# Graph aggregation layer, then masked multi-head attention, both with residuals

A Trainium2 kernel in Tile, and a series of changes to it. Each change is traced through the code, then its result is given.

The 64 batches are handled as `NG` = 32 groups of two. A first loop runs `layer0` for each group and leaves the residual and the hidden activations in DRAM, and a second loop, with some steps before and after it, forms queries, keys, scores, values, attention and the output projection. Each 2×2 block product uses seven partial products (`project`), with a further level inside (`project2`) from group 2 on, outside `layer0`. Work is issued by hand: generators yield one step at a time, `tick()` advances a clock, `after` enters work for a later tick, and `bank`/`give` share out eight PSUM banks. Sums of the denominators and of their reciprocals are kept in `stats`, and if one exceeds `BOUND` the whole result is computed again by `general_path`.

## The inputs

The reference program's inputs, by name, type and shape:

~~~text
x: float32 [64, 256, 512]
adj: float32 [256, 256]
L0_gnn_weight: float32 [512, 512]
L0_gnn_bias: float32 [512]
L1_gnn_Wq: float32 [512, 512]
L1_gnn_bq: float32 [512]
L1_gnn_Wk: float32 [512, 512]
L1_gnn_bk: float32 [512]
L1_gnn_Wv: float32 [512, 512]
L1_gnn_bv: float32 [512]
L1_gnn_Wo: float32 [512, 512]
L1_gnn_bo: float32 [512]
~~~

## The kernel

This version passes the check below.

~~~python
from contextlib import ExitStack
import concourse.bass as bass
import concourse.tile as tile
from concourse import mybir
from concourse.masks import make_identity
from concourse._compat import with_exitstack
F32 = mybir.dt.float32
I32 = mybir.dt.int32
AF = mybir.ActivationFunctionType
ALU = mybir.AluOpType
AX = mybir.AxisListType
P = 128
EPS = 1e-5
SCALE = 1.0 / 8.0
MASKED = -1000000000.0
BOUND = 1.0e22
def load_weight(nc, pool, w, name):
    t = pool.tile([P, w.shape[0] // P, w.shape[1]], F32, name=name)
    nc.sync.dma_start(t, w.rearrange("(c p) o -> p c o", p=P))
    return t
def load_row(queue, pool, b, name):
    t = pool.tile([P, b.shape[0]], F32, name=name)
    queue.dma_start(t, bass.AP(tensor=b.tensor, offset=b.offset, ap=[[0, P], [1, b.shape[0]]]))
    return t
def load_column(nc, pool, b, name):
    t = pool.tile([P, b.shape[0] // P], F32, name=name)
    nc.sync.dma_start(t, b.rearrange("(c p) -> p c", p=P))
    return t
def moments(nc, pool, mv, t, src, name):
    st = pool.tile([P, nc.vector.BN_STATS_DIM], F32, tag="st", name=f"st_{name}_{t}")
    nc.vector.bn_stats(st, src)
    nc.vector.bn_aggr(mv[:, t, :], st)
def norm_scales(nc, pool, mhalf, mv, name):
    n = mv.shape[1]
    rs = pool.tile([P, n], F32, tag="rs", name=f"rs_{name}")
    nb = pool.tile([P, n], F32, tag="nb", name=f"nb_{name}")
    nc.vector.tensor_scalar(rs, mv[:, :, 1], EPS, None, op0=ALU.add)
    nc.vector.tensor_scalar(nb, mv[:, :, 0], -1.0, None, op0=ALU.mult)
    nc.gpsimd.tensor_tensor(rs, rs, mhalf[:, :n], op=ALU.pow)
    nc.gpsimd.tensor_tensor(nb, nb, rs, op=ALU.mult)
    return rs, nb
def general_path(tc, x, adj, w0, b0, wq, bq, wk, bk, wv, bv, wo, bo, out):
    nc = tc.nc
    B, N, D = x.shape
    H, HD = 8, D // 8
    DC, NT, HP = D // P, N // P, H // 2
    with ExitStack() as ctx:
        const = ctx.enter_context(tc.tile_pool(name="g_const", bufs=1))
        act = ctx.enter_context(tc.tile_pool(name="g_act", bufs=1))
        att = ctx.enter_context(tc.tile_pool(name="g_att", bufs=2))
        small = ctx.enter_context(tc.tile_pool(name="g_small", bufs=2))
        psum = ctx.enter_context(tc.tile_pool(name="g_psum", bufs=1, space=bass.MemoryType.PSUM))
        adj_sb = const.tile([P, NT, N], F32, name="g_adj")
        nc.sync.dma_start(adj_sb, adj.rearrange("(t p) m -> p t m", p=P))
        w0_sb = load_weight(nc, const, w0, "g_w0")
        wq_sb = load_weight(nc, const, wq, "g_wq")
        wk_sb = load_weight(nc, const, wk, "g_wk")
        wv_sb = load_weight(nc, const, wv, "g_wv")
        wo_sb = load_weight(nc, const, wo, "g_wo")
        b0_r = load_row(nc.sync, const, b0, "g_b0")
        bv_r = load_row(nc.sync, const, bv, "g_bv")
        bo_r = load_row(nc.sync, const, bo, "g_bo")
        bq_c = load_column(nc, const, bq, "g_bq")
        bk_c = load_column(nc, const, bk, "g_bk")
        ident = const.tile([P, P], F32, name="g_ident")
        make_identity(nc, ident)
        mhalf = const.tile([P, NT], F32, name="g_mhalf")
        nc.vector.memset(mhalf, -0.5)
        adjT = const.tile([P, NT, N], F32, name="g_adjT")
        pa = psum.tile([P, NT, N], F32, tag="mm", name="g_pa", bufs=2)
        for k in range(NT):
            for t in range(NT):
                nc.tensor.transpose(pa[:, k, t * P:(t + 1) * P], adj_sb[:, t, k * P:(k + 1) * P], ident)
        nc.vector.tensor_copy(adjT, pa)
        mask = const.tile([P, NT, N], F32, name="g_mask")
        nc.vector.tensor_scalar(mask, adj_sb, -1.0, 1.0, op0=ALU.mult, op1=ALU.add)
        nc.vector.tensor_scalar(mask, mask, MASKED, None, op0=ALU.mult)
        mask_b = mask.rearrange("p t m -> p (t m)")[:, None, :].to_broadcast([P, 2, NT * N])
        def body(i):
            xt = act.tile([P, NT, D], F32, name="g_xt")
            nc.sync.dma_start(xt, x[bass.ds(i, 1)].rearrange("b (t p) d -> p (b t) d", p=P))
            mv = small.tile([P, NT, 2], F32, name="g_mv0")
            for t in range(NT):
                moments(nc, small, mv, t, xt[:, t, :], "g0")
            rs, nb = norm_scales(nc, small, mhalf, mv, "g0")
            h = act.tile([P, NT, D], F32, name="g_h")
            for t in range(NT):
                nc.scalar.activation(h[:, t, :], xt[:, t, :], AF.Relu, bias=nb[:, t:t + 1], scale=rs[:, t:t + 1])
            nc.gpsimd.tensor_tensor(xt, xt, b0_r[:, None, :].to_broadcast([P, NT, D]), op=ALU.add)
            yT = act.tile([P, DC, N], F32, name="g_yT")
            for d in range(DC):
                ps = psum.tile([P, N], F32, tag="mm", name=f"g_py{d}", bufs=2)
                for k in range(NT):
                    nc.tensor.matmul(ps, h[:, k, d * P:(d + 1) * P], adjT[:, k, :],
                                     start=(k == 0), stop=(k == NT - 1))
                nc.scalar.copy(yT[:, d, :], ps)
            x1 = act.tile([P, NT, D], F32, name="g_x1")
            mv = small.tile([P, NT, 2], F32, name="g_mv1")
            for t in range(NT):
                ps = psum.tile([P, D], F32, tag="mm", name=f"g_pw{t}", bufs=2)
                for d in range(DC):
                    nc.tensor.matmul(ps, yT[:, d, t * P:(t + 1) * P], w0_sb[:, d, :],
                                     start=(d == 0), stop=(d == DC - 1))
                nc.vector.tensor_tensor(x1[:, t, :], ps, xt[:, t, :], op=ALU.add)
                moments(nc, small, mv, t, x1[:, t, :], "g1")
            rs, nb = norm_scales(nc, small, mhalf, mv, "g1")
            h1T = act.tile([P, DC, N], F32, name="g_h1T")
            for t in range(NT):
                h1 = act.tile([P, D], F32, name="g_h1")
                nc.scalar.activation(h1, x1[:, t, :], AF.Relu, bias=nb[:, t:t + 1], scale=rs[:, t:t + 1])
                ps = psum.tile([P, DC, P], F32, tag="mm", name=f"g_ph{t}", bufs=2)
                for d in range(DC):
                    nc.tensor.transpose(ps[:, d, :], h1[:, d * P:(d + 1) * P], ident)
                nc.vector.tensor_copy(h1T[:, :, t * P:(t + 1) * P], ps)
            nc.gpsimd.tensor_tensor(x1, x1, bo_r[:, None, :].to_broadcast([P, NT, D]), op=ALU.add)
            qk = []
            for w, bias, n in ((wq_sb, bq_c, "q"), (wk_sb, bk_c, "k")):
                o = act.tile([P, HP, N], F32, name=f"g_{n}T")
                for m in range(HP):
                    ps = psum.tile([P, N], F32, tag="mm", name=f"g_p{n}{m}", bufs=2)
                    for d in range(DC):
                        nc.tensor.matmul(ps, w[:, d, m * P:(m + 1) * P], h1T[:, d, :],
                                         start=(d == 0), stop=(d == DC - 1))
                    nc.scalar.activation(o[:, m, :], ps, AF.Identity, bias=bias[:, m:m + 1])
                qk.append(o)
            v = act.tile([P, NT, D], F32, name="g_v")
            for t in range(NT):
                ps = psum.tile([P, D], F32, tag="mm", name=f"g_pv{t}", bufs=2)
                for d in range(DC):
                    nc.tensor.matmul(ps, h1T[:, d, t * P:(t + 1) * P], wv_sb[:, d, :],
                                     start=(d == 0), stop=(d == DC - 1))
                nc.vector.tensor_tensor(v[:, t, :], ps, bv_r, op=ALU.add)
            oT = act.tile([P, HP, N], F32, name="g_oT")
            for hp in range(HP):
                ps = psum.tile([P, 2, NT * N], F32, tag="sc", name=f"g_sc{hp}")
                for t in range(NT):
                    for j in range(2):
                        nc.tensor.matmul(ps[:, j, t * N:(t + 1) * N],
                                         qk[0][j * HD:(j + 1) * HD, hp, t * P:(t + 1) * P],
                                         qk[1][j * HD:(j + 1) * HD, hp, :], start=True, stop=True)
                a = att.tile([P, 2 * NT, N], F32, tag="a", name=f"g_a{hp}")
                nc.vector.scalar_tensor_tensor(a.rearrange("p (j t) m -> p j (t m)", j=2), ps, SCALE, mask_b,
                                               op0=ALU.mult, op1=ALU.add)
                nmax = small.tile([P, 2 * NT], F32, name="g_nmax")
                nc.vector.tensor_reduce(nmax, a, AX.X, ALU.max, negate=True)
                den = small.tile([P, 2 * NT], F32, name="g_den")
                for i4 in range(2 * NT):
                    nc.scalar.activation(a[:, i4, :], a[:, i4, :], AF.Exp, bias=nmax[:, i4:i4 + 1],
                                         accum_out=den[:, i4:i4 + 1])
                rden = small.tile([P, 2 * NT], F32, name="g_rden")
                nc.vector.reciprocal(rden, den)
                for i4 in range(2 * NT):
                    nc.gpsimd.tensor_scalar(a[:, i4, :], a[:, i4, :], rden[:, i4:i4 + 1], None, op0=ALU.mult)
                po = psum.tile([P, N], F32, tag="po", name=f"g_po{hp}")
                aT = att.tile([P, 2, NT, N], F32, tag="aT", name=f"g_aT{hp}")
                for j in range(2):
                    ps = psum.tile([P, NT, N], F32, tag="mm", name=f"g_tr{hp}{j}", bufs=2)
                    for k in range(NT):
                        for t in range(NT):
                            nc.tensor.transpose(ps[:, k, t * P:(t + 1) * P],
                                                a[:, j * NT + t, k * P:(k + 1) * P], ident)
                    nc.scalar.copy(aT[:, j], ps)
                    for k in range(NT):
                        nc.tensor.matmul(po[j * HD:(j + 1) * HD, :], v[:, k, (2 * hp + j) * HD:(2 * hp + j + 1) * HD],
                                         aT[:, j, k, :], start=(k == 0), stop=(k == NT - 1))
                nc.vector.tensor_copy(oT[:, hp, :], po)
            for t in range(NT):
                ps = psum.tile([P, D], F32, tag="mm", name=f"g_pp{t}", bufs=2)
                for c in range(HP):
                    nc.tensor.matmul(ps, oT[:, c, t * P:(t + 1) * P], wo_sb[:, c, :],
                                     start=(c == 0), stop=(c == HP - 1))
                nc.vector.tensor_tensor(x1[:, t, :], ps, x1[:, t, :], op=ALU.add)
            nc.sync.dma_start(out[bass.ds(i, 1)].rearrange("b (t p) d -> p (b t) d", p=P), x1)
        with tc.For_i(0, B, 1) as i:
            body(i)
@with_exitstack
def kernel_body(
    ctx: ExitStack,
    tc: tile.TileContext,
    x: bass.AP,
    adj: bass.AP,
    w0: bass.AP,
    b0: bass.AP,
    wq: bass.AP,
    bq: bass.AP,
    wk: bass.AP,
    bk: bass.AP,
    wv: bass.AP,
    bv: bass.AP,
    wo: bass.AP,
    bo: bass.AP,
    out: bass.AP,
):
    nc = tc.nc
    B, N, D = x.shape
    H, HD = 8, D // 8
    DC = D // P
    NT = N // P
    GB = 2
    T = GB * NT
    GN = GB * N
    NG = B // GB
    HQ = 2
    HF = D // 2
    assert (N, D, HD, GN) == (256, 512, 64, 512)
    keep = ctx.enter_context(tc.tile_pool(name="keep", bufs=1))
    stats = keep.tile([P, 2, NG * HQ], F32, name="stats")
    flag = keep.tile([1, 1], I32, name="flag")
    main = ExitStack()
    const = main.enter_context(tc.tile_pool(name="const", bufs=1))
    dram = main.enter_context(tc.tile_pool(name="between", bufs=1, space=bass.MemoryType.DRAM))
    xpool = main.enter_context(tc.tile_pool(name="x", bufs=4))
    act = main.enter_context(tc.tile_pool(name="act", bufs=1))
    tmp = main.enter_context(tc.tile_pool(name="tmp", bufs=3))
    small = main.enter_context(tc.tile_pool(name="small", bufs=4))
    psum = main.enter_context(tc.tile_pool(name="psum", bufs=1, space=bass.MemoryType.PSUM))
    main.enter_context(tc.manual_schedule())
    free_banks, bank_of = list(range(8)), {}
    def bank(shape, name):
        i = free_banks.pop(0)
        t = psum.tile(shape, F32, tag=f"bank{i}", name=name)
        bank_of[id(t)] = (i, t)
        return t
    def give(t):
        free_banks.append(bank_of.pop(id(t))[0])
    clock, later, entered = [0], [], [0]
    def after(delay, fn, *args):
        entered[0] += 1
        later.append((clock[0] + delay, entered[0], fn, args))
    def tick():
        clock[0] += 1
        due = sorted((e for e in later if e[0] <= clock[0]), key=lambda e: e[:2])
        later[:] = [e for e in later if e[0] > clock[0]]
        for _, _, fn, args in due:
            fn(*args)
    X, H0, Q, K, V, OT = {}, {}, {}, {}, {}, {}
    NI = P // 32
    def by_block(dram_k, i):
        return dram_k.rearrange("(i t b) d -> i b t d", i=NI, t=NT)[i]
    def blocks_of(xt, i, k):
        return xt[32 * i:32 * i + 32, k * NT:(k + 1) * NT, :]
    def load(g):
        X[g] = xpool.tile([P, T, D], F32, tag="x", name=f"x_{g}")
        for k in range(GB):
            for i in range(NI):
                nc.sync.dma_start(blocks_of(X[g], i, k), by_block(x[g * GB + k], i))
    def quarter(xt, i, k):
        return xt[:, k * NT:(k + 1) * NT, i * HF:(i + 1) * HF]
    X1 = [dram.tile([GB, N, D], F32, name=f"residual_{g}") for g in range(NG)]
    HT = [dram.tile([P, DC, NI, GB, N // NI], F32, name=f"hidden_{g}") for g in range(NG)]
    load(0)
    adj_r = tmp.tile([P, NT, N], F32, tag="u", name="adj_r")
    for i in range(NI):
        nc.scalar.dma_start(adj_r[32 * i:32 * i + 32], by_block(adj, i))
    b0_r = load_row(nc.scalar, const, b0, "b0_r")
    w0_sb = load_weight(nc, const, w0, "w0_sb")
    ident = const.tile([P, P], F32, name="ident")
    make_identity(nc, ident)
    mhalf = const.tile([P, T], F32, name="mhalf")
    nc.vector.memset(mhalf, -0.5)
    ones = const.tile([P, HD], F32, name="ones")
    nc.vector.memset(ones, 1.0)
    adjT = const.tile([P, NT, N], F32, name="adjT")
    def turn_adjacency():
        adj_p = tmp.tile([P, NT, N], F32, tag="u", name="adj_p")
        for u in range(NT):
            nc.vector.tensor_copy(adj_p[:, u, :].rearrange("p (t i b) -> p i t b", i=NI, t=NT),
                                  adj_r[:, u, :].rearrange("p (i t b) -> p i t b", i=NI, t=NT))
        pa = bank([P, NT, N], "pa")
        for t in range(NT):
            for u in range(NT):
                nc.tensor.transpose(pa[:, t, u * P:(u + 1) * P],
                                    adj_p[:, u, t * P:(t + 1) * P], ident)
        nc.vector.tensor_copy(adjT, pa)
        give(pa)
    maskT = const.tile([P, NT, N], F32, name="maskT")
    maskT_f = maskT.rearrange("p k n -> p (k n)")
    top = const.tile([P, N], F32, name="top")
    top_b = top[:, None, :].to_broadcast([P, 2 * NT, N])
    def masks():
        adj_sb = tmp.tile([P, NT, N], F32, tag="u", name="adj_sb")
        nc.sync.dma_start(adj_sb, adj.rearrange("(t p) m -> p t m", p=P))
        yield
        pm = bank([P, NT, N], "pm")
        for k in range(NT):
            for t in range(NT):
                nc.tensor.transpose(pm[:, k, t * P:(t + 1) * P], adj_sb[:, t, k * P:(k + 1) * P], ident)
        nc.vector.tensor_scalar(maskT, pm, -1.0, 1.0, op0=ALU.mult, op1=ALU.add)
        give(pm)
        yield
        nc.vector.tensor_scalar(maskT, maskT, MASKED, None, op0=ALU.mult)
        yield
        nc.vector.tensor_scalar(adj_sb, adj_sb, -1.0, 1.0, op0=ALU.mult, op1=ALU.add)
        yield
        nc.vector.tensor_scalar(adj_sb, adj_sb, MASKED, None, op0=ALU.mult)
        yield
        rowmax = small.tile([P, NT], F32, tag="rowmax", name="rowmax", bufs=1)
        nc.vector.tensor_reduce(rowmax, adj_sb, AX.X, ALU.max)
        spread = tmp.tile([P, NT, P], F32, tag="u", name="spread")
        nc.vector.tensor_copy(spread, rowmax[:, :, None].to_broadcast([P, NT, P]))
        yield
        pt = bank([P, N], "pt")
        for t in range(NT):
            nc.tensor.transpose(pt[:, t * P:(t + 1) * P], spread[:, t, :], ident)
        nc.vector.tensor_copy(top, pt)
        give(pt)
    L1 = {}
    def load_layer1(n):
        w, bias = {"q": (wq, bq), "k": (wk, bk), "v": (wv, bv), "o": (wo, bo)}[n]
        if n in "qk":
            L1[n] = load_weight(nc, const, w, f"w{n}_sb"), load_column(nc, const, bias, f"b{n}_c")
        elif n == "v":
            L1[n] = load_weight(nc, const, w, "wv_sb"), None
        else:
            bv_c = const.tile([P, DC], F32, name="bv_c")
            wo_sb = const.tile([P, DC, D], F32, name="wo_sb")
            wo_v = w.rearrange("(q h f r) o -> h r q f o", q=HQ, h=4, f=2)
            bv_v = bv.rearrange("(q h f r) -> h r q f", q=HQ, h=4, f=2)
            for h in range(4):
                for q in range(HQ):
                    nc.sync.dma_start(wo_sb[32 * h:32 * h + 32, 2 * q:2 * q + 2, :], wo_v[h, :, q])
                    nc.sync.dma_start(bv_c[32 * h:32 * h + 32, 2 * q:2 * q + 2], bv_v[h, :, q])
            L1[n] = wo_sb, load_row(nc.sync, const, bias, "bo_r"), bv_c
    def out_bias():
        wo_sb, bo_r, bv_c = L1["o"]
        bvb = tmp.tile([P, DC, P], F32, tag="u", name="bvb")
        nc.vector.tensor_copy(bvb, bv_c[:, :, None].to_broadcast([P, DC, P]))
        yield
        ps = bank([P, D], "pbo")
        for d in range(DC):
            nc.tensor.matmul(ps, bvb[:, d, :], wo_sb[:, d, :], start=(d == 0), stop=(d == DC - 1))
        nc.vector.tensor_tensor(bo_r, ps, bo_r, op=ALU.add)
        give(ps)
    W = {}
    def weight_sums(eng, w, n, spread=None):
        def part(i, j):
            return w[:, 2 * j:2 * j + 2, i * HF:(i + 1) * HF]
        s = {m: const.tile([P, 2, HF], F32, name=f"w{n}_{m}") for m in ("s1", "s2", "s4")}
        ops = ((s["s1"], part(1, 0), part(1, 1), ALU.add), (s["s2"], s["s1"], part(0, 0), ALU.subtract),
               (part(1, 0), part(0, 0), part(1, 0), ALU.subtract), (s["s4"], part(0, 1), s["s2"], ALU.subtract))
        for i, (o, p, q, op) in enumerate(ops):
            todo = lambda o=o, p=p, q=q, op=op: eng.tensor_tensor(o, p, q, op=op)
            if spread is None:
                todo()
            else:
                after(spread[i], todo)
        W[n] = dict(s, a11=part(0, 0), a12=part(0, 1), a22=part(1, 1), s3=part(1, 0))
    class Halves:
        def __init__(self, name, tokens, which):
            self.tokens = tokens
            self.t = {n: act.tile([P, 2, N], F32, tag=f"{n}{which}", name=f"{n}_{name}")
                      for n in ("t1", "t2", "t3", "t4")}
        def operand(self, n, c=slice(0, 2)):
            if n[0] == "t":
                return self.t[n][:, c, :]
            j, k = int(n[1]) - 1, int(n[2]) - 1
            return self.tokens[k][:, 2 * j:2 * j + 2, :][:, c, :]
        def sums(self, eng, which=("t1", "t2", "t3", "t4"), c=slice(0, 2)):
            args = {"t1": ("b12", "b11"), "t2": ("b22", "t1"), "t3": ("b22", "b12"), "t4": ("b21", "t2")}
            for n in which:
                p, q = args[n]
                eng.tensor_tensor(self.t[n][:, c, :], self.operand(p, c), self.operand(q, c), op=ALU.subtract)
    def product(ps, s, a, halves, b, by_token, start=True, stop=True):
        for m in range(2):
            for c in range(2):
                w, y = s[a][:, c, :], halves.operand(b, c)
                lhs, rhs = (y[:, m * P:(m + 1) * P], w) if by_token else (w[:, m * P:(m + 1) * P], y)
                nc.tensor.matmul(ps[:, m, :], lhs, rhs, start=(start and m + c == 0), stop=(c == 1),
                                 skip_group_check=True)
    def project(s, halves, by_token, name, place, first, done=None):
        def put(ps, i, k):
            first(place(i, k), ps, i)
        def more(ps, i, k):
            o = place(i, k)
            add(o, ps, o)
        def complete(i, k):
            if done:
                done(i, k)
        pa = bank([P, 2, N], f"{name}a")
        product(pa, s, "a11", halves, "b11", by_token, stop=False)
        put(pa, 0, 0)
        yield
        pb = bank([P, 2, N], f"{name}b")
        product(pb, s, "a12", halves, "b21", by_token)
        more(pb, 0, 0)
        give(pb)
        complete(0, 0)
        yield
        product(pa, s, "s2", halves, "t2", by_token, start=False, stop=False)
        put(pa, 1, 0)
        yield
        pc = bank([P, 2, N], f"{name}c")
        product(pc, s, "s3", halves, "t3", by_token, stop=False)
        put(pc, 1, 1)
        yield
        product(pa, s, "s1", halves, "t1", by_token, start=False, stop=False)
        more(pa, 1, 1)
        complete(1, 1)
        yield
        product(pc, s, "a22", halves, "t4", by_token, start=False)
        more(pc, 1, 0)
        give(pc)
        complete(1, 0)
        yield
        product(pa, s, "s4", halves, "b22", by_token, start=False)
        put(pa, 0, 1)
        give(pa)
        complete(0, 1)
        yield
    ONCE = {"a12": "b21", "a22": "t4", "s4": "b22"}
    FIRST2 = 2
    W2, spare = {}, []
    def block_sums(n):
        todo = []
        for a in ONCE:
            w = W[n][a]
            def part(i, j):
                return w[:, j, i * P:(i + 1) * P]
            s1, s2, s4 = (spare.pop(0) for _ in range(3))
            W2[n, a] = dict(a11=part(0, 0), a12=part(0, 1), a22=part(1, 1), s1=s1, s2=s2, s3=part(1, 0), s4=s4)
            for o, p, q, op in ((s1, part(1, 0), part(1, 1), ALU.add), (s2, s1, part(0, 0), ALU.subtract),
                                (part(1, 0), part(0, 0), part(1, 0), ALU.subtract), (s4, part(0, 1), s2, ALU.subtract)):
                todo.append((nc.gpsimd.tensor_tensor, o, p, q, op))
        return todo
    class Blocks:
        def __init__(self, x, t):
            self.x, self.t = x, t
        def operand(self, n):
            if n[0] == "t":
                return self.t[..., {"t1": 0, "t3": 1, "t2": 2, "t4": 3}[n], :]
            return self.x[..., int(n[1]) - 1, int(n[2]) - 1, :]
        def sums(self, eng):
            t, op = self.t, ALU.subtract
            eng.tensor_tensor(t[..., 0:2, :], self.x[..., :, 1, :], self.x[..., 0, :, :], op=op)
            eng.tensor_tensor(t[..., 2, :], self.operand("b22"), t[..., 0, :], op=op)
            eng.tensor_tensor(t[..., 3, :], self.operand("b21"), t[..., 2, :], op=op)
    def project2(n, halves, blocks, by_token, name, place, first, done=None, add_up=False):
        s = W[n]
        def part(t, i, k):
            m, h = (k, i) if by_token else (i, k)
            t = t if m is None else t[:, m:m + 1, :]
            return t.rearrange("p m (h j) -> p (m h) j", j=P) if h is None else t[:, :, h * P:(h + 1) * P]
        class Inner:
            def __init__(self, a, i, k, own, shared):
                self.w, self.x, self.own, self.shared = W2[n, a], blocks[ONCE[a]], own, shared
                self.sum, self.r = shared[:, 0:1, :], shared[:, 1:2, :]
                self.o = place(i, k)
            def mm(self, o, a, b, start=False):
                lhs, rhs = self.w[a], self.x.operand(b)
                if by_token:
                    lhs, rhs = rhs, lhs
                nc.tensor.matmul(o[:, 0, :], lhs, rhs, start=start, stop=True, skip_group_check=True)
            def begin(self, src, i, k):
                first(part(self.o, i, k), src, 0, None if by_token else i)
            def add(self, src, i, k):
                o = part(self.o, i, k)
                add(o, src if src.shape[1] == o.shape[1] else src.to_broadcast([P, o.shape[1], P]), o)
            def u1(self):
                self.mm(self.sum, "a11", "b11", True)
            def only(self, *quarters, fresh=False):
                for q in quarters:
                    a, b = {(0, 0): ("a12", "b21"), (0, 1): ("s4", "b22"), (1, 0): ("a22", "t4")}[q]
                    self.mm(part(self.own, *q), a, b, fresh)
                    fresh = False
            def u2(self):
                self.mm(self.sum, "s2", "t2")
            def s3t3(self):
                self.mm(self.r, "s3", "t3")
            def u3(self):
                self.mm(self.sum, "s1", "t1")
        def put(ps, i, k):
            first(place(i, k), ps, i)
        def more(ps, i, k):
            o = place(i, k)
            add(o, ps, o)
        def complete(i, k):
            if done:
                done(i, k)
        pa = bank([P, 2, N], f"{name}a")
        product(pa, s, "a11", halves, "b11", by_token, stop=False)
        put(pa, 0, 0)
        yield
        pc = bank([P, 2, N], f"{name}c")
        product(pc, s, "s3", halves, "t3", by_token, stop=False)
        put(pc, 1, 1)
        yield
        product(pa, s, "s2", halves, "t2", by_token, start=False, stop=False)
        put(pa, 1, 0)
        yield
        inner = []
        for a, i, k, own in (("a12", 0, 0, None), ("a22", 1, 0, pc), ("s4", 0, 1, pa)):
            inner.append(Inner(a, i, k, own, bank([P, 2, P], f"{name}{i}{k}")))
            inner[-1].u1()
        p2, p4, p3 = inner
        for p in inner:
            if p is not p3 or add_up:
                p.add(p.sum, 0, 0)
            else:
                p3.begin(p3.sum, 0, 0)
        p2.own = pb = bank([P, 2, N], f"{name}b")
        p2.only((0, 0), (0, 1), (1, 0), fresh=True)
        for m, n in ((0, N), (1, P)) if add_up else ((slice(0, 3), P),):
            o, u = (t if add_up else t.rearrange("p m (h j) -> p (m h) j", j=P) for t in (p2.o, pb))
            add(o[:, m, 0:n], u[:, m, 0:n], o[:, m, 0:n])
        give(pb)
        yield
        product(pa, s, "s1", halves, "t1", by_token, start=False, stop=False)
        more(pa, 1, 1)
        complete(1, 1)
        yield
        for p in inner:
            p.u2()
            p.s3t3()
            if p is not p3 or add_up:
                p.add(p.sum, 1, 0)
                p.add(p.r, 1, None)
            else:
                p3.begin(p3.sum, 1, 0)
                p3.begin(p3.r, 1, 1)
                p3.add(p3.r, 1, 0)
        yield
        p4.only((0, 0), (0, 1), (1, 0))
        p3.only((0, 1), (0, 0), (1, 0))
        more(pc, 1, 0)
        give(pc)
        if add_up:
            more(pa, 0, 1)
        else:
            p3.begin(part(pa, 0, 1), 0, 1)
            p3.add(part(pa, 0, 0), 0, 0)
            p3.add(part(pa, 1, None), 1, None)
        give(pa)
        for p, c in zip(inner, ((0, 0), (1, 0), (0, 1))):
            p.u3()
            p.add(p.sum, None, 1)
            give(p.shared)
            complete(*c)
        yield
    def add(o, ps, u):
        nc.vector.tensor_tensor(o, ps, u, op=ALU.add)
    def add_to(o, ps, i):
        add(o, ps, o)
    def ready(g, moments_at, scales_at, relus_at, biases_at, batches=1):
        xt = X[g]
        mv = small.tile([P, T, 2], F32, tag="mv", name=f"mv0_{g}")
        n = T // batches
        h = []
        def scales(i):
            h.append(norm_scales(nc, small, mhalf, mv[:, i * n:(i + 1) * n, :], f"0_{g}_{i}"))
            if i == 0:
                H0[g] = act.tile([P, T, D], F32, tag="h", name=f"h_{g}", bufs=2)
        def relu(t):
            rs, nb = h[t // n]
            nc.scalar.activation(H0[g][:, t, :], xt[:, t, :], AF.Relu,
                                 bias=nb[:, t % n:t % n + 1], scale=rs[:, t % n:t % n + 1])
        def bias(t):
            nc.gpsimd.tensor_tensor(xt[:, t, :], xt[:, t, :], b0_r, op=ALU.add)
        for t in range(T):
            after(moments_at[t], moments, nc, small, mv, t, xt[:, t, :], f"0_{g}")
            if (t + 1) % n == 0:
                after(scales_at[t // n], scales, t // n)
            after(relus_at[t], relu, t)
            after(biases_at[t], bias, t)
    def layer0(g):
        xt, h = X.pop(g), H0.pop(g)
        yT = act.tile([P, DC, GN], F32, tag=f"yT{g % 2}", name=f"yT_{g}")
        halves = Halves(f"y_{g}", [yT[:, :, k * N:(k + 1) * N] for k in range(GB)], g % 2 if g < NG - 1 else 0)
        pss = {}
        def adjacency(d, b):
            if d not in pss:
                pss[d] = bank([P, GN], f"py_{g}_{d}")
            for k in range(NT):
                nc.tensor.matmul(pss[d][:, b * N:(b + 1) * N], h[:, b * NT + k, d * P:(d + 1) * P],
                                 adjT[:, k, :], start=(k == 0), stop=(k == NT - 1))
        if g == 0:
            for d in range(DC):
                adjacency(d, 0)
        for d in range(DC):
            for b in range(1 if g == 0 else 0, GB):
                adjacency(d, b)
            ps = pss.pop(d)
            nc.scalar.copy(yT[:, d, :], ps)
            give(ps)
            halves.sums(nc.gpsimd, ("t1",) if d < 2 else ("t2",), d % 2)
            if d == 3:
                halves.sums(nc.gpsimd, ("t3", "t4"))
            yield
        mv = small.tile([P, T, 2], F32, tag="mv", name=f"mv1_{g}")
        st = [small.tile([P, 2, nc.vector.BN_STATS_DIM], F32, tag="st1", name=f"st1_{g}_{t}", bufs=8) for t in range(T)]
        h1 = act.tile([P, T, D], F32, tag="h1", name=f"h1_{g}")
        r = act.tile([P, DC * NI, GB, NT, 32], F32, tag="r", name=f"r_{g}")
        done = []
        def relu(k, rs, nb):
            for t in range(NT):
                nc.scalar.activation(h1[:, k * NT + t, :], xt[:, k * NT + t, :], AF.Relu,
                                     bias=nb[:, t:t + 1], scale=rs[:, t:t + 1])
        def turn(k):
            for t in range(NT):
                nc.vector.transpose(r[:, :, k, t, :], h1[:, k * NT + t, :].rearrange("p (j b) -> p j b", b=32))
        def leave_residual(k):
            for i in range(NI):
                nc.sync.dma_start(by_block(X1[g][k], i), blocks_of(xt, i, k))
        def leave_hidden():
            dst = HT[g].rearrange("(j f) d i k n -> i f d j (k n)", f=32)
            for i in range(NI):
                nc.sync.dma_start(dst[i], r[32 * i:32 * i + 32].rearrange("p (d j) k t b -> p d j (k t b)", j=NI))
        def finished(i, k):
            o = quarter(xt, i, k)
            for t in range(NT):
                nc.vector.bn_stats(st[k * NT + t][:, i, :], o[:, t, :])
            done.append(k)
            if done.count(k) == 2:
                s = slice(k * NT, (k + 1) * NT)
                for t in range(k * NT, (k + 1) * NT):
                    nc.vector.bn_aggr(mv[:, t, :], st[t])
                rs, nb = norm_scales(nc, small, mhalf, mv[:, s, :], f"1_{g}_{k}")
                wait = 2 if g < NG - 1 else 3
                after(wait, relu, k, rs, nb)
                after(1 if len(done) < 4 else 2, leave_residual, k)
                after(wait + 1, turn, k)
                if len(done) == 4:
                    after(wait + 2, leave_hidden)
        yield from project(W["0"], halves, True, f"w_{g}", lambda i, k: quarter(xt, i, k), add_to, finished)
    H1T, HH, HO = {}, {}, {}
    def load_hidden(g):
        H1T[g] = xpool.tile([P, GB, DC, N], F32, tag="x", name=f"h1T_{g}")
        for k in range(GB):
            nc.sync.dma_start(H1T[g][:, k].rearrange("p d n -> p (d n)").rearrange("p (i n) -> p i n", n=N // NI),
                              HT[g][:, :, :, k, :].rearrange("p d i n -> p (d i) n"))
    def load_residual(g):
        X[g] = xpool.tile([P, T, D], F32, tag="x", name=f"x1_{g}")
        nc.sync.dma_start(X[g], X1[g].rearrange("k (t p) d -> p (k t) d", p=P))
    def hidden_sums(g, *steps):
        HH[g] = Halves(f"h_{g}", [H1T[g][:, k] for k in range(GB)], 0 if g else 1)
        for step, n in zip(steps, ("t3", "t1", "t2", "t4")):
            after(step, HH[g].sums, nc.gpsimd, (n,))
    H2, O2 = {}, {}
    def block_hidden(g, step):
        t = act.tile([P, GB, 4, P], F32, tag="t2", name=f"t2_{g}")
        t4 = act.tile([P, 4, P], F32, tag="t24", name=f"t24_{g}")
        x = H1T[g][:, :, 2:4, :].rearrange("p k c (n j) -> p k c n j", j=P)
        H2[g] = block_sums_of(x, t, HH[g], t4, nc.gpsimd, step)
    def block_outputs(g, eng, step):
        x = OT[g][:, 2:4, :].rearrange("p c (k n j) -> p k c n j", k=GB, j=P)
        if g < NG - 1:
            t4 = act.tile([P, 4, P], F32, tag="t24o", name=f"t24o_{g}")
            t = AS["rest"][:, 2:4, :].rearrange("p k (q j) -> p k q j", j=P)
        else:
            t4 = act.tile([P, 4, P], F32, tag="t24", name=f"t24o_{g}")
            t = act.tile([P, GB, 4, P], F32, tag="t2", name=f"t2o_{g}")
        O2[g] = block_sums_of(x, t, HO[g], t4, eng, step)
    def block_sums_of(x, t, halves, t4, eng, step):
        both = Blocks(x, t)
        last = Blocks(halves.t["t4"].rearrange("p c (n j) -> p c n j", j=P), t4)
        after(step, both.sums, eng)
        after(step + 1, last.sums, eng)
        return {"b21": Blocks(x[:, 0], t[:, 0]), "b22": Blocks(x[:, 1], t[:, 1]), "t4": last}
    def queries_keys(g):
        for n, store in (("q", Q), ("k", K)):
            store[g] = {}
            bias = L1[n][1]
            def first(o, ps, i, m=None):
                for c in range(2) if m is None else (m,):
                    to, src = (o[:, c, :], ps[:, c, :]) if m is None else (o, ps)
                    nc.scalar.activation(to, src, AF.Identity, bias=bias[:, 2 * i + c:2 * i + c + 1])
            def place(i, k):
                if (i, k) not in store[g]:
                    store[g][i, k] = act.tile([P, 2, N], F32, tag=f"{n}{i}{k}", name=f"{n}_{g}_{i}{k}")
                return store[g][i, k]
            if g < FIRST2:
                yield from project(W[n], HH[g], False, f"{n}_{g}", place, first)
            else:
                yield from project2(n, HH[g], H2[g], False, f"{n}_{g}", place, first)
    def values(g):
        v = act.tile([P, HQ, GB, NT, HF], F32, tag="yT0", name=f"v_{g}")
        V[g] = {(i, k): v[:, i, k] for i in range(HQ) for k in range(GB)}
        def first(o, ps, i, m=None):
            nc.scalar.copy(o, ps)
        def place(i, k):
            return V[g][i, k]
        if g < FIRST2:
            yield from project(W["v"], HH.pop(g), True, f"v_{g}", place, first)
        else:
            yield from project2("v", HH.pop(g), H2.pop(g), True, f"v_{g}", place, first)
    def quarter_of(batch, i):
        return batch.rearrange("(t p) d -> p t d", p=P)[:, :, i * HF:(i + 1) * HF]
    def post(g):
        xt = X.pop(g)
        halves = HO.pop(g)
        def place(i, k):
            return quarter(xt, i, k)
        complete = []
        def done(i, k):
            complete.append(k)
            if g == NG - 1:
                nc.sync.dma_start(quarter_of(out[g * GB + k], i), quarter(xt, i, k))
            elif complete.count(k) == 2:
                nc.sync.dma_start(out[g * GB + k].rearrange("(t p) d -> p t d", p=P), xt[:, k * NT:(k + 1) * NT, :])
        if g < FIRST2:
            yield from project(W["o"], halves, True, f"o_{g}", place, add_to, done)
        else:
            yield from project2("o", halves, O2.pop(g), True, f"o_{g}", place, add_to, done, add_up=True)
    A, AS = {}, {}
    def score(g, qd, sum_delay):
        pair = [act.tile([P, GB, 2 * NT, N], F32, tag="h", name=f"a_{g}_{qd}_{c}", bufs=2) for c in range(2)]
        for c in range(2):
            for b in range(GB):
                ps = [bank([P, NT * N], f"sc_{g}_{qd}_{c}{b}_{j}") for j in range(2)]
                q, k = Q[g][qd, b], K[g][qd, b]
                for kt in range(NT):
                    for j in range(2):
                        nc.tensor.matmul(ps[j][:, kt * N:(kt + 1) * N],
                                         k[j * HD:(j + 1) * HD, c, kt * P:(kt + 1) * P],
                                         q[j * HD:(j + 1) * HD, c, :], start=True, stop=True)
                a = A[c, b] = pair[c][:, b]
                for j in range(2):
                    nc.vector.scalar_tensor_tensor(a[:, j * NT:(j + 1) * NT, :].rearrange("p k n -> p (k n)"),
                                                   ps[j], SCALE, maskT_f, op0=ALU.mult, op1=ALU.add)
                    give(ps[j])
                if (g, qd) == (NG - 1, 1) and c + b == 2:
                    after(2, lambda a: nc.vector.tensor_tensor(a, a, top_b, op=ALU.subtract), a)
                else:
                    nc.gpsimd.tensor_tensor(a, a, top_b, op=ALU.subtract)
                after((3, 4, 5, 8 if sum_delay > 3 else 6)[2 * c + b], exponent, a)
                after(sum_delay + 2 * c + b, key_sum, g, qd, c, b)
    def exponent(a):
        nc.scalar.activation(a, a, AF.Exp)
    def key_sum(g, qd, c, b):
        if c + b == 0:
            AS["all"] = act.tile([P, 2, GB, 2, N], F32, tag="h1", name=f"as_{g}_{qd}")
        AS[c, b] = AS["all"][:, c, b]
        a4 = A[c, b].rearrange("p (j k) n -> p j k n", j=2)
        nc.gpsimd.tensor_tensor(AS[c, b], a4[:, :, 0, :], a4[:, :, 1, :], op=ALU.add)
    def attend(g, qd):
        pd = bank([P, GN], f"pden_{g}_{qd}")
        po = [bank([P, GN], f"pav_{g}_{qd}_{f}") for f in range(2)]
        for b in range(GB):
            for h in range(4):
                nc.tensor.matmul(pd[h * 32:(h + 1) * 32, b * N:(b + 1) * N], ones[:, 0:32], AS[h // 2, b][:, h % 2, :],
                                 start=True, stop=True, tile_position=(0, h * 32))
        for b in range(GB):
            v = V[g][qd, b]
            for k in range(NT):
                for f in range(2):
                    for h in range(4):
                        nc.tensor.matmul(po[f][h * 32:(h + 1) * 32, b * N:(b + 1) * N],
                                         v[:, k, h * HD + f * 32:h * HD + f * 32 + 32],
                                         A[h // 2, b][:, (h % 2) * NT + k, :],
                                         start=(k == 0), stop=(k == NT - 1), tile_position=(0, h * 32))
        i = g * HQ + qd
        if i == 0:
            AS["rest"] = act.tile([P, 4, GN], F32, tag="yT1", name="rest")
        den, rden = AS["rest"][:, 0, :], AS["rest"][:, 1, :]
        nc.scalar.activation(den, pd, AF.Identity, accum_out=stats[:, 0, i:i + 1])
        give(pd)
        def invert(c):
            nc.vector.reciprocal(rden[:, c * P:(c + 1) * P], den[:, c * P:(c + 1) * P])
        early = 2 if g >= FIRST2 and (g, qd) != (NG - 1, 1) else 4
        for c in range(early):
            invert(c)
        if qd == 0:
            last = g == NG - 1
            OT[g] = (xpool if last else act).tile([P, DC, GN], F32, tag="x" if last else "r", name=f"oT_{g}")
            HO[g] = Halves(f"o_{g}", [OT[g][:, :, k * N:(k + 1) * N] for k in range(GB)], 0 if last else 1)
        def note():
            nc.scalar.activation(den, rden, AF.Identity, accum_out=stats[:, 1, i:i + 1])
        def divide():
            for c in range(early, 4):
                invert(c)
            for f in range(2):
                nc.vector.tensor_tensor(OT[g][:, 2 * qd + f, :], po[f], rden, op=ALU.mult)
                give(po[f])
            if g < NG - 1:
                after(3, note)
            else:
                note()
            eng = nc.gpsimd if g < NG - 1 else nc.vector
            wait = 5 if g == NG - 2 else 0
            sums = lambda: HO[g].sums(eng, ("t3", "t2", "t4"))
            if qd == 0:
                HO[g].sums(eng, ("t1",))
            else:
                if wait:
                    after(wait, sums)
                else:
                    sums()
                if g >= FIRST2:
                    block_outputs(g, eng, wait + 2)
        after(1, divide)
    def run(gen, steps=99):
        for _ in zip(range(steps), gen):
            tick()
    side = [[] for _ in range(NG)]
    mask_steps, bias_steps = masks(), out_bias()
    STEPS = 11
    for i, n in enumerate("qkvo"):
        side[2 + 2 * i].append((load_layer1, n))
        side[4 + 4 * i].append((lambda n: weight_sums(nc.gpsimd, L1[n][0], n, [2 + STEPS * j for j in range(4)]), n))
    for i in range(2):
        side[13 + i].append((lambda: next(bias_steps, None),))
    for i in range(7):
        side[20 + i].append((lambda: next(mask_steps, None),))
    ready(0, (0, 0, 2, 2), (0, 2), (1, 1, 3, 3), (5, 5, 6, 6), batches=2)
    load(1)
    tick()
    turn_adjacency()
    tick()
    weight_sums(nc.vector, w0_sb, "0", (0, 0, 6, 7))
    load(2)
    tick()
    tick()
    for g in range(NG):
        for fn, *args in side[g]:
            fn(*args)
        if g == 0:
            ready(1, (1, 2, 3, 4), (5,), (6, 7, 8, 9), (7, 8, 9, 10))
            ready(2, (8, 8, 10, 11), (12,), (16, 17, 18, 19), (17, 18, 19, 20))
        elif g + 2 < NG:
            ready(g + 2, (1, 4, 7, 8), (9,), (16, 17, 18, 19), (17, 17, 18, 19))
        if g == NG - 2:
            hidden_sums(0, 1, 2, 16, 16)
        steps = layer0(g)
        run(steps, 4)
        if g + 3 < NG:
            load(g + 3)
        if g == NG - 3:
            load_hidden(0)
        if g == NG - 1:
            load_hidden(1)
            break
        run(steps)
    run(queries_keys(0))
    score(0, 0, 12)
    tick()
    run(steps)
    hidden_sums(1, 1, 2, 6, 7)
    run(values(0))
    for g in range(NG):
        attend(g, 0)
        load_residual(g)
        if g + 2 < NG:
            load_hidden(g + 2)
        score(g, 1, 5 if g < NG - 1 else 3)
        tick()
        for t in range(T):
            after((9 if g < NG - 1 else 4) + t, lambda t, xt: nc.gpsimd.tensor_tensor(xt[:, t, :], xt[:, t, :], L1["o"][1], op=ALU.add), t, X[g])
        if g == 0:
            for n, tag in ((4 * DC, "w0_sb"), (4, "w0_s1"), (4, "w0_s2"), (4, "w0_s4"), (4, "adjT"), (4, "b0_r")):
                t = const.tile([P, n, P], F32, tag=tag, name=f"spare_{tag}")
                spare.extend(t[:, i, :] for i in range(n))
        for n, at in (("q", 7),) if g == 0 else (("k", 1), ("v", 5)) if g == 1 else (("o", 2),) if g == 2 else ():
            for i, work in enumerate(block_sums(n)):
                after(at + i // 3, *work)
        if g + 1 < NG:
            run(queries_keys(g + 1))
        else:
            last = post(g - 1)
            run(last, 5)
        attend(g, 1)
        if g + 1 < NG:
            score(g + 1, 0, 5)
            tick()
            run(values(g + 1))
            if g + 2 < NG:
                hidden_sums(g + 2, 2, 3, 4, 5)
                if g + 2 >= FIRST2:
                    block_hidden(g + 2, 6)
                run(post(g))
    tick()
    run(last)
    last = post(NG - 1)
    run(last, 4)
    bad = tmp.tile([P, 2 * NG * HQ], F32, tag="u", name="bad")
    worst = small.tile([P, 1], F32, tag="worst", name="worst", bufs=1)
    nc.vector.tensor_scalar(bad, stats.rearrange("p s i -> p (s i)"), BOUND, None, op0=ALU.is_gt)
    nc.vector.tensor_reduce(worst, bad, AX.X, ALU.max)
    pf = bank([1, 1], "pf")
    nc.tensor.matmul(pf, worst, ones[:, 0:1], start=True, stop=True)
    nc.vector.tensor_copy(flag, pf)
    give(pf)
    run(last)
    main.close()
    again = nc.values_load(flag[0:1, 0:1], min_val=0, max_val=P)
    with tc.If(again > 0):
        general_path(tc, x, adj, w0, b0, wq, bq, wk, bk, wv, bv, wo, bo, out)
_INS = ['x', 'adj', 'L0_gnn_weight', 'L0_gnn_bias', 'L1_gnn_Wq', 'L1_gnn_bq', 'L1_gnn_Wk', 'L1_gnn_bk',
        'L1_gnn_Wv', 'L1_gnn_bv', 'L1_gnn_Wo', 'L1_gnn_bo']
_OUTS = [((64, 256, 512), 'float32')]
def kernel(**inputs):
    import numpy as _np
    import concourse.bacc as _bacc
    import concourse.tile as _tile
    from concourse import mybir as _mybir
    from concourse.bass_utils import run_bass_kernel_spmd as _run
    nc = _bacc.Bacc("TRN2", target_bir_lowering=False, num_devices=1)
    arrays, args = {}, []
    for name in _INS:
        a = _np.ascontiguousarray(inputs[name])
        arrays[f"in_{name}_dram"] = a
        args.append(nc.dram_tensor(f"in_{name}_dram", a.shape, _mybir.dt.from_np(a.dtype), kind="ExternalInput").ap())
    for i, (shape, dtype) in enumerate(_OUTS):
        dt = _mybir.dt.from_np(_np.dtype(dtype))
        args.append(nc.dram_tensor(f"out_{i}_dram", shape, dt, kind="ExternalOutput").ap())
    with _tile.TileContext(nc) as tc:
        kernel_body(tc, *args)
    r = _run(nc, [arrays], core_ids=[0])
    got = tuple(r.results[0][f"out_{i}_dram"] for i in range(len(_OUTS)))
    return got[0]
~~~

## The check

Each version is built for the chip and then run in the instruction-level simulator with its race detector on. The run must end, and the outputs must be finite and agree with the reference within bounds. A version can fail by a data race (a PSUM bank conflict among them), a semaphore race, a deadlock, NaN or inf, wrong values, a read of memory that it has not written, or a refusal by the build. The simulator fills memory that was never written with NaN and refuses most reads of bytes that still belong to an earlier tile. Tile gives a tile its slot at its first write; tiles of one tag take their slots in the order in which the code first writes them, while other ready work may be reordered; a deadlock over slots is found when the kernel is built.

## Change 1, to the kernel above

~~~diff
--- before.py
+++ after.py
@@ -721,7 +721,7 @@
                     after(2, lambda a: nc.vector.tensor_tensor(a, a, top_b, op=ALU.subtract), a)
                 else:
                     nc.gpsimd.tensor_tensor(a, a, top_b, op=ALU.subtract)
-                after((3, 4, 5, 8 if sum_delay > 3 else 6)[2 * c + b], exponent, a)
+                after((3, 4, 5, 8)[2 * c + b], exponent, a)
                 after(sum_delay + 2 * c + b, key_sum, g, qd, c, b)
     def exponent(a):
         nc.scalar.activation(a, a, AF.Exp)
@@ -840,7 +840,7 @@
         load_residual(g)
         if g + 2 < NG:
             load_hidden(g + 2)
-        score(g, 1, 5 if g < NG - 1 else 3)
+        score(g, 1, 5)
         tick()
         for t in range(T):
             after((9 if g < NG - 1 else 4) + t, lambda t, xt: nc.gpsimd.tensor_tensor(xt[:, t, :], xt[:, t, :], L1["o"][1], op=ALU.add), t, X[g])
~~~

The change schedules the fourth exponent of every score call eight ticks later and passes sum_delay 5 to every score(g, 1, ...) call, the last group included. Two things are to be checked: whether every exponent and key_sum of the last group's second score is emitted before attend(NG - 1, 1) reads A and AS, and whether each exponent is emitted before the key_sum that reads the same tile.

`score(NG - 1, 1, 5)` enters its `key_sum` calls 5, 6, 7 and 8 ticks ahead and its exponents 3, 4, 5 and 8 ahead. Before `attend(g, 1)` the code makes one `tick()` and the five of `run(last, 5)`, six in all. Both `key_sum` calls with c = 1 are still in `later`, so `AS[1, b]` points into the tile that the group's earlier score filled.

Both tiles have tag `h1`, with one slot. The new tile's first `key_sum` waits until the old tile's readers are done. Those now include the h = 2 and 3 matmuls of this `attend`. They stand behind its h = 0 matmul into `pd`, which needs the new tile. The code sets the order under `tc.manual_schedule()`, and matmuls start in program order (the Trainium skill, "TensorE: Matmul & The Clock Gate"), so the circle is closed.

At the second place, exponents at 3, 4, 5, 8 precede sums at 5, 6, 7, 8; on tick 8 `entered` puts the exponent first. `A[1, 1]` also reaches `attend` without its exponent, a fault of values that only a run shows. The build stops earlier, at the slot.

Verdict: it deadlocks.

Result: the version deadlocked.

~~~text
DeadlockException: Deadlock detected!
Tile as_31_1_21457 (needed by I-21458, InstTensorTensor from kernel.py::733) is waiting for a slot of tag 'h1' of pool 'act' (bufs=1); all of that tag's slots are held by as_31_0_21276.
If the tiles on a line above must be live at the same time, raise bufs= for their tag or give some of them another tag.
  line 904, in kernel: with _tile.TileContext(nc) as tc:
~~~

## Change 2, to the kernel above

~~~diff
--- before.py
+++ after.py
@@ -786,7 +786,7 @@
                     sums()
                 if g >= FIRST2:
                     block_outputs(g, eng, wait + 2)
-        after(1, divide)
+        after(1 if g < NG - 1 or qd else 8, divide)
     def run(gen, steps=99):
         for _ in zip(range(steps), gen):
             tick()
@@ -840,7 +840,7 @@
         load_residual(g)
         if g + 2 < NG:
             load_hidden(g + 2)
-        score(g, 1, 5 if g < NG - 1 else 3)
+        score(g, 1, 5)
         tick()
         for t in range(T):
             after((9 if g < NG - 1 else 4) + t, lambda t, xt: nc.gpsimd.tensor_tensor(xt[:, t, :], xt[:, t, :], L1["o"][1], op=ALU.add), t, X[g])
~~~

The change delays divide to eight ticks after the last group's first attend and passes sum_delay 5 to every score(g, 1, ...) call. Two things are to be checked: whether the last group's first divide reads its own rden, with enough entries left in free_banks while it holds both po banks, and whether every key_sum of the last score is emitted before attend(NG - 1, 1) reads AS.

`attend(NG - 1, 0)` gives `pd` back and keeps two `po` banks until `divide`, now due 8 ticks ahead. Before `attend(g, 1)` the clock advances by one `tick()` and the five of `run(last, 5)`, so 6, and `divide` is still in `later`. The scores in between return their banks at once.

Those five steps of `post(NG - 2)` run `project2` to its fifth yield. They take `pa`, `pc`, three shared banks and `pb`, and return only `pb`, so five stay held. With the two `po` banks that is 7 of 8. `attend(NG - 1, 1)` takes the eighth for `pd`, and the first `bank` call of its `po` list finds no entry in `free_banks`.

Two more faults lie behind that line. This `attend` would overwrite `den` and `rden` in `AS["rest"]` before the late `divide` uses them. At the second place, `key_sum` is due at 5, 6, 7 and 8, so two calls would come after `AS` is read. The bank list is met first, because `po` is taken before `attend` issues anything, and the build stops there.

Verdict: the build refuses it.

Result: the version was refused by the build.

~~~text
IndexError: pop from empty list
  line 905, in kernel: kernel_body(tc, *args)
  line 859, in kernel_body: attend(g, 1)
  line 736, in attend: po = [bank([P, GN], f"pav_{g}_{qd}_{f}") for f in range(2)]
  line 220, in bank: i = free_banks.pop(0)
~~~

## Change 3, to the kernel above

~~~diff
--- before.py
+++ after.py
@@ -518,7 +518,6 @@
                 p3.begin(p3.sum, 1, 0)
                 p3.begin(p3.r, 1, 1)
                 p3.add(p3.r, 1, 0)
-        yield
         p4.only((0, 0), (0, 1), (1, 0))
         p3.only((0, 1), (0, 0), (1, 0))
         more(pc, 1, 0)
~~~

The change removes one yield from project2, so the u2 and s3t3 products and the closing products of the inner blocks share one step and each project2 takes one tick fewer. Two things are to be checked: whether the block sums in O2 and H2 are emitted before project2 reads them, and whether all exponent and key_sum calls of each score are emitted before the attend that reads them.

`block_hidden(g + 2, 6)` enters its sums 6 and 7 ticks ahead. `run(post(g))` supplies at least six ticks and the `tick()` after the next score another, all before `queries_keys(g + 2)`. For `O2` the tightest group is NG - 1: its sums come 3 and 4 ticks after `attend(NG - 1, 1)`. `post(NG - 1)` starts after tick 2, passes ticks 3 and 4 behind its first two steps, and reads the blocks in its fourth. This place holds.

`score(NG - 1, 0, 5)` enters `key_sum` at 5, 6, 7 and 8. After it come one `tick()` and `run(values(g + 1))`, now six ticks. `if g + 2 < NG` is false for g = NG - 2, so no `post` adds more: seven ticks. `attend(NG - 1, 0)` finds `AS[1, 1]` still pointing into the previous score's tile.

Tag `h1` has one slot. The new tile's first `key_sum` waits for that old tile's readers, which now include the b = 1, h = 2 and 3 matmuls; these follow the b = 0 matmuls, which need the new tile. The code sets the order under `tc.manual_schedule()`, and matmuls keep it (the Trainium skill, "TensorE: Matmul & The Clock Gate"), so nothing can move. `A[1, 1]` also lacks its exponent, but the slot stops the build first.

Verdict: it deadlocks.

Result: the version deadlocked.

~~~text
DeadlockException: Deadlock detected!
Tile as_31_0_21276 (needed by I-21277, InstTensorTensor from kernel.py::732) is waiting for a slot of tag 'h1' of pool 'act' (bufs=1); all of that tag's slots are held by as_30_1_21035.
If the tiles on a line above must be live at the same time, raise bufs= for their tag or give some of them another tag.
  line 903, in kernel: with _tile.TileContext(nc) as tc:
~~~

## Change 4, to the kernel above

~~~diff
--- before.py
+++ after.py
@@ -581,9 +581,9 @@
             ps = pss.pop(d)
             nc.scalar.copy(yT[:, d, :], ps)
             give(ps)
-            halves.sums(nc.gpsimd, ("t1",) if d < 2 else ("t2",), d % 2)
+            halves.sums(nc.gpsimd, ("t1",) if d < 2 else ("t3", "t2"), d % 2)
             if d == 3:
-                halves.sums(nc.gpsimd, ("t3", "t4"))
+                halves.sums(nc.gpsimd, ("t4",))
             yield
         mv = small.tile([P, T, 2], F32, tag="mv", name=f"mv1_{g}")
         st = [small.tile([P, 2, nc.vector.BN_STATS_DIM], F32, tag="st1", name=f"st1_{g}_{t}", bufs=8) for t in range(T)]
~~~

The change makes layer0 form t3 one chunk at a time, ahead of t2, in the steps for d = 2 and d = 3, leaving only t4 to the end of the last step. Two things are to be checked: whether each chunk of t3 reads only yT chunks already copied from PSUM, and whether t4 is still formed from both finished chunks of t2 before project reads it.

`sums` forms t3 as `("b22", "b12")`, and `operand` maps these to chunks 2, 3 and 0, 1 of batch 1. With `d % 2` as c, the step d = 2 reads chunks 2 and 0, and d = 3 reads chunks 3 and 1. `nc.scalar.copy(yT[:, d, :], ps)` stands above `sums` in the same step and covers all 512 columns, so both batches. Chunks 0 and 1 were copied two steps earlier. Every read follows its writer in the code and is tracked as a dependence.

The t2 chunk of each step uses the t1 chunk formed at d = 0 or 1. At d = 3 the call for `("t4",)` follows the one that forms t2's second chunk, and its default c is `slice(0, 2)`, so it reads both. `project` begins after the loop and reads t2 in its third step, t3 in its fourth and t4 in its sixth.

Only t3's first write moves, from d = 3 to d = 2. The earlier `layer0` tile of its tag had its last product issued when `run(steps)` drained that group's generator, so the single slot comes free without this group.

Verdict: it passes the check.

Result: the version passed the check.

## Change 5, to the kernel above

~~~diff
--- before.py
+++ after.py
@@ -379,6 +379,13 @@
         pa = bank([P, 2, N], f"{name}a")
         product(pa, s, "a11", halves, "b11", by_token, stop=False)
         put(pa, 0, 0)
+        yield
+        pc = bank([P, 2, N], f"{name}c")
+        product(pc, s, "s3", halves, "t3", by_token, stop=False)
+        put(pc, 1, 1)
+        yield
+        product(pa, s, "s2", halves, "t2", by_token, start=False, stop=False)
+        put(pa, 1, 0)
         yield
         pb = bank([P, 2, N], f"{name}b")
         product(pb, s, "a12", halves, "b21", by_token)
~~~

The change inserts two steps into project ahead of the pb product, an s3 product into a new bank pc and an s2 product into pa, each with its put, and leaves the later steps as printed. Two things are to be checked: whether every bank that project takes is returned to free_banks, and whether each product enters its bank and its quarter exactly as often as the sum requires.

`project` now binds `pc` at two lines. The inserted `pc = bank([P, 2, N], f"{name}c")` comes before `pb`, and the original line with the same text comes after `put(pa, 1, 0)` and replaces the name. `give(pc)` then returns only the second bank. `pa` and `pb` go back, but the first `pc` never does, so each call loses one of eight.

`layer0` calls `project` once a group, with its adjacency banks already given back. Group 5 starts with three free, exactly enough for `pa`, the first `pc` and `pb`, and leaves two. In group 6, `pa` and the inserted `pc` take both, and `pb = bank([P, 2, N], f"{name}b")` finds `free_banks` with no entry.

At the second place, s2 with t2 is accumulated into `pa` twice, and `put(pa, 1, 0)` and `put(pc, 1, 1)` run twice. In `layer0` the put is `add_to`, so quarters (1, 0) and (1, 1) count these terms too often, and `pa` carries the extra term onward. That is a fault of values, visible only in a run. The missing bank stops the build before any run.

Verdict: the build refuses it.

Result: the version was refused by the build.

~~~text
IndexError: pop from empty list
  line 798, in run: for _ in zip(range(steps), gen):
  line 630, in layer0: yield from project(W["0"], halves, True, f"w_{g}", lambda i, k: quarter(xt, i, k), add_to, finished)
  line 390, in project: pb = bank([P, 2, N], f"{name}b")
  line 220, in bank: i = free_banks.pop(0)
~~~

## Change 6, to the kernel above

~~~diff
--- before.py
+++ after.py
@@ -759,9 +759,8 @@
         for c in range(early):
             invert(c)
         if qd == 0:
-            last = g == NG - 1
-            OT[g] = (xpool if last else act).tile([P, DC, GN], F32, tag="x" if last else "r", name=f"oT_{g}")
-            HO[g] = Halves(f"o_{g}", [OT[g][:, :, k * N:(k + 1) * N] for k in range(GB)], 0 if last else 1)
+            OT[g] = act.tile([P, DC, GN], F32, tag="r", name=f"oT_{g}")
+            HO[g] = Halves(f"o_{g}", [OT[g][:, :, k * N:(k + 1) * N] for k in range(GB)], 1)
         def note():
             nc.scalar.activation(den, rden, AF.Identity, accum_out=stats[:, 1, i:i + 1])
         def divide():
~~~

The change gives the last group's OT tile tag r in act and its Halves index 1, as for the other groups, in place of tag x in xpool and index 0. Two things are to be checked: whether post(NG - 2) makes its last read of the earlier oT tile before divide first writes the new one, and whether the same order holds for the tiles t11 to t41.

`if g + 2 < NG` is false for g = NG - 2, so `post(NG - 2)` starts only as `last`, after `attend(NG - 1, 0)`, its score and one `tick()`. `after(1, divide)` fires in that tick. The multiply into the new `OT` therefore stands before the products that read the earlier one, and tag `r` has one slot.

The multiply, on VectorE, waits for the earlier tile's release, which needs `post`'s block products of step four. On TensorE these follow `product(pa, s, "s2", ...)`, which waits until VectorE's `put(pa, 0, 0)` has read `pa`. That add stands behind the multiply. The code sets the order under `tc.manual_schedule()`, VectorE's queue is strict FIFO and matmuls keep program order (the Trainium skill, "PSUM — Partial Sum Buffer"). The circle is closed.

At the second place, t31 and t21 are read in steps two and three, before they are rewritten. t11 is rewritten in that same first `divide`, yet read in step five; t41 is rewritten one tick after `attend(NG - 1, 1)`, yet read by `p4.only` in step seven. Both orders break too, but the multiply precedes these writes on VectorE, so the build meets `r` first.

Verdict: it deadlocks.

Result: the version deadlocked.

~~~text
DeadlockException: Deadlock detected!
Tile oT_31_21369 (needed by I-21418, InstTensorTensor from kernel.py::770) is waiting for a slot of tag 'r' of pool 'act' (bufs=1); all of that tag's slots are held by oT_30_20944.
If the tiles on a line above must be live at the same time, raise bufs= for their tag or give some of them another tag.
  line 903, in kernel: with _tile.TileContext(nc) as tc:
~~~
